# A change to a kernel

A Trainium2 kernel in raw Bass. Each change is traced through the code before it is run; then its result is given, and at the end why.

## The inputs

From the reference program:

~~~python
kernel_name = 'mk_flamingo_gated_d1_seqx_r8_3e94d3'
~~~

The reference program's inputs, by name, type and shape:

~~~text
x: float32 [8, 128, 128]
ctx_1024: float32 [8, 128, 128]
mask_BxS2_bk1: bool [8, 128]
mask_BxS2_bk0: bool [8, 128]
g_xattn: float32 [1]
g_ffn: float32 [1]
L0_ffn_Wfc_s: float32 [128, 512]
L0_ffn_bfc_s: float32 [512]
L0_ffn_Wproj_s: float32 [512, 128]
L0_ffn_bproj_s: float32 [128]
L0_ffn_Wr: float32 [128, 8]
L0_ffn_Wfc: float32 [8, 128, 512]
L0_ffn_bfc: float32 [8, 512]
L0_ffn_Wproj: float32 [8, 512, 128]
L0_ffn_bproj: float32 [8, 128]
~~~

## The kernel

This version passes the check below. Parts that the changes do not touch are left out, as marked.

~~~python
from contextlib import ExitStack
import concourse.bass as bass
from concourse import mybir
F32 = mybir.dt.float32
F32R = mybir.dt.float32r
BF16 = mybir.dt.bfloat16
U8 = mybir.dt.uint8
U32 = mybir.dt.uint32
ALU = mybir.AluOpType
ACT = mybir.ActivationFunctionType
AX_X = mybir.AxisListType.X
# ... lines 12 to 30 stand in the diff
    assert S == P and D == P and N == 512 and E % 2 == 0 and C == 4
    gates_dram = nc.dram_tensor("gates_scratch", (E, B * S), F32, kind="Internal").ap()
    with ExitStack() as ctx:
        def sb(name, shape, dt=F32):
            return ctx.enter_context(nc.sbuf_tensor(name, shape, dt))
        def sem(name):
            return ctx.enter_context(nc.semaphore(name))
        x_sb = sb("x_sb", [P, B, D])
# ... lines 39 to 41 left out
        xcT = sb("xcT", [P, B, S])
# ... lines 43 to 45 left out
        x2 = sb("x2", [P, B, D])
        x2n = sb("x2n", [P, B, D])
        tok_hi = sb("tok_hi", [P, HALVES, N], F32R)
        tok_lo = sb("tok_lo", [P, HALVES, N], F32R)
        stats = sb("stats", [P, B, 6])
        moments1 = sb("moments1", [P, B, 2])
# ... lines 52 to 57 stand in the diff
        smax = sb("smax", [P, B])
        neg_max = sb("neg_max", [P, B])
        denom = sb("denom", [P, B])
        inv_denom = sb("inv_denom", [P, B])
# ... lines 62 to 76 stand in the diff
        top_idx = sb("top_idx", [P, B, 8], U32)
        top_idx_f = sb("top_idx_f", [P, B, 2])
        logits_sb = sb("logits_sb", [P, B, E])
# ... lines 80 to 86 stand in the diff
        gatesT = sb("gatesT", [E, HALVES, N])
        raw = [sb(f"raw{s}", [P, 2 * HID]) for s in range(2)]
        fc_hi = [sb(f"fc_hi{s}", [P, HID], F32R) for s in range(2)]
        fc_lo = [sb(f"fc_lo{s}", [P, HID], F32R) for s in range(2)]
        pj_hi = [sb(f"pj_hi{s}", [P, HID], F32R) for s in range(2)]
        pj_lo = [sb(f"pj_lo{s}", [P, HID], F32R) for s in range(2)]
        bias = [sb(f"bias{s}", [P, C + 1]) for s in range(2)]
        gate_bc = [sb(f"gate_bc{s}", [P, HALVES * N]) for s in range(2)]
# ... lines 95 to 97 left out
        gated = sb("gated", [P, HALVES, N])
        acc = sb("acc", [P, HALVES, N])
        y = sb("y", [P, B, D])
        ps_h = [ctx.enter_context(nc.psum_tensor(f"ps_h{i}", [P, N], F32)) for i in range(4)]
        ps_o = [ctx.enter_context(nc.psum_tensor(f"ps_o{i}", [P, N], F32)) for i in range(HALVES)]
        ps_m = [ctx.enter_context(nc.psum_tensor(f"ps_m{i}", [P, N], F32)) for i in range(2)]
        ps_ctxT = [ps_m[0], ps_m[1]]
        ps_xcT = [ps_h[0], ps_h[1], ps_m[0]]
        ps_scores = [ps_o[0], ps_o[1], ps_m[1]]
        ps_probsT = [ps_h[2], ps_h[3], ps_o[0]]
        ps_att = [ps_h[0], ps_h[1], ps_o[1]]
        ps_tokT = [ps_h[2], ps_h[3], ps_m[0]]
        ps_logits = [ps_m[1][:, 0:BH * E], ps_m[0][:, 0:BH * E]]
# ... lines 111 to 117 stand in the diff
        out_stored = sem("out_stored")
        ident_zero, ident_ready, consts_ready = sem("ident_zero"), sem("ident_ready"), sem("consts_ready")
        ones_ready, mask_f_ready, neg_ready, warm_ready = sem("ones_ready"), sem("mask_f_ready"), sem("neg_ready"), sem("warm_ready")
# ... lines 121 to 127 stand in the diff
        probsT_ps, probsT_ready, att_ps, x2_ready = sem("probsT_ps"), sem("probsT_ready"), sem("att_ps"), sem("x2_ready")
# ... lines 129 to 137 stand in the diff
        def some(t, batches):
            return t[:, batches.start:batches.stop, :].rearrange("p b d -> p (b d)")
        def columns(ps, batches):
            return ps[:, 0:len(batches) * P]
# ... lines 142 to 144 left out
        def at_least(eng, s, value):
            if not isinstance(value, int) or value > 0:
                eng.wait_ge(s, value)
        block = ctx.enter_context(nc.Block())
        @block.sync
        def _(sp):
            def weights(slot, n):
                sp.dma_start(raw[slot][:, :], w_all[bass.ds(n, 1), :, :].rearrange("n p w -> (n p) w")).then_inc(w_in[slot], 16)
# ... lines 153 to 183 stand in the diff
            sp.wait_ge(out_stored, 16 * 3)
        @block.tensor
        def _(pe):
            def transposes(ps, src, batches, ready):
                for j, b in enumerate(batches):
                    last = nc.tensor.transpose(ps[:, j * P:(j + 1) * P], src[:, b, :], ident[:, :])
                last.then_inc(ready, 1)
# ... lines 191 to 194 left out
            def scores(part):
                pe.wait_ge(ctxT_ready, PARTS[part].start // BH + 1)
                pe.wait_ge(xcT_ready, part + 1)
                for j, b in enumerate(PARTS[part]):
                    last = nc.tensor.matmul(ps_scores[part][:, j * P:(j + 1) * P], xcT[:, b, :], ctxT[:, b, :],
                                            start=False, stop=(j == len(PARTS[part]) - 1))
                last.then_inc(scores_ps, 1)
            def probs_transposed(part):
                pe.wait_ge(probs_ready, part + 1)
                transposes(ps_probsT[part], probs, PARTS[part], probsT_ps)
            def attention(part):
                pe.wait_ge(probsT_ready, part + 1)
                pe.wait_ge(v_ready, PARTS[part].start // BH + 1)
                for j, b in enumerate(PARTS[part]):
                    last = nc.tensor.matmul(ps_att[part][:, j * P:(j + 1) * P], probsT[:, b, :], v_masked[:, b, :],
                                            start=True, stop=True)
                last.then_inc(att_ps, 1)
            def tokens_transposed(part):
                pe.wait_ge(x2n_ready, part + 1)
# ... lines 214 to 220 stand in the diff
            pe.wait_ge(ones_ready, 1)
            pe.wait_ge(neg_ready, 1)
# ... lines 223 to 227 left out
            scores(0)
            scores(1)
            pe.wait_ge(xc_ready, 3)
# ... lines 231 to 243 stand in the diff
                return nc.tensor.matmul(ps, w_lo, m_hi, start=False, stop=stop)
            def first_product(slot, h, c, g):
                at_least(pe, gelu_done, g - 3)
# ... lines 247 to 256 stand in the diff
                    o = ps_logits[h][:, b * E:(b + 1) * E]
                    cols = slice(b * P, (b + 1) * P)
                    last = three_passes(o, tok_hi[:, h, cols], tok_lo[:, h, cols], wr_hi[:, :], wr_lo[:, :], True, True)
                last.then_inc(logits_ps, 1)
            def gates_transposed(h):
                pe.wait_ge(gates_ready, h + 1)
                for b in range(BH):
                    last = nc.tensor.transpose(ps_gatesT[h][0:E, b * P:(b + 1) * P], gates[:, h * BH + b, :], ident[:, :])
# ... lines 265 to 329 stand in the diff
            act.wait_ge(warm_ready, 1)
            nc.scalar.activation(warm[:, 1:2], warm[:, 0:1], ACT.Exp)
            act.wait_ge(key_row_in, 16)
            nc.scalar.activation(neg_row[:, :], key_words[:, :].bitcast(U8), ACT.Copy, bias=MASK_NEG,
# ... lines 334 to 344 stand in the diff
                    last = nc.scalar.activation(probs[:, b, :], ps_scores[part][:, j * P:(j + 1) * P], ACT.Exp,
                                                bias=neg_max[:, b:b + 1], scale=exp_scale[:, b:b + 1], accum_out=denom[:, b:b + 1])
                last.then_inc(probs_ready, 1)
            def probs_evacuated(part):
# ... lines 349 to 384 stand in the diff
            def chain(ins):
                steps[0] += 1
                ins.then_inc(dve_step, 1)
                dve.wait_ge(dve_step, steps[0])
            def variance(src, batches, moments, var, ready):
# ... lines 390 to 396 left out
                nc.vector.tensor_scalar(var[:, cols], moments[:, cols, 1], LN_EPS, None, ALU.add).then_inc(ready, 1)
# ... lines 398 to 409 left out
            def row_scales(part):
                cols = slice(PARTS[part].start, PARTS[part].stop)
                dve.wait_ge(probs_ready, part + 1)
                chain(nc.vector.reciprocal(inv_denom[:, cols], denom[:, cols]))
                chain(nc.vector.tensor_tensor(row_scale[:, cols], inv_denom[:, cols], q_scale[:, cols], ALU.mult))
            def residual(part):
                dve.wait_ge(att_ps, part + 1)
                for j, b in enumerate(PARTS[part]):
                    last = nc.vector.scalar_tensor_tensor(x2[:, b, :], ps_att[part][:, j * P:(j + 1) * P],
                                                          row_scale[:, b:b + 1], x_sb[:, b, :], ALU.mult, ALU.add)
                last.then_inc(x2_ready, 1)
            def normalise(part):
                dve.wait_ge(rstd2_ready, part + 1)
                for b in PARTS[part]:
                    last = nc.vector.tensor_scalar(x2n[:, b, :], x2[:, b, :], moments2[:, b, 0:1], rstd[:, 1, b:b + 1],
                                                   ALU.subtract, ALU.mult)
                last.then_inc(x2n_ready, 1)
            def split_tokens(part):
                dve.wait_ge(tok_hi_ready, part + 1)
                nc.vector.tensor_tensor(tokens(tok_lo, PARTS[part]), columns(ps_tokT[part], PARTS[part]),
                                        tokens(tok_hi, PARTS[part]).bitcast(F32), ALU.subtract).then_inc(tok_ready, 1)
            nc.vector.memset(warm[:, :], 0.0).then_inc(warm_ready, 1)
            nc.vector.memset(ones_row[:, :], 1.0).then_inc(ones_ready, 1)
            dve.wait_ge(x_in[0], 16)
# ... lines 434 to 441 stand in the diff
            chain(nc.vector.tensor_scalar(exp_scale[:, 0:BH], rstd[:, 0, 0:BH], SCALE, None, ALU.mult))
            centre(PARTS[2])
            largest_score(0)
            largest_score(1)
            dve.wait_ge(rstd1_ready, 2)
            chain(nc.vector.tensor_scalar(exp_scale[:, BH:B], rstd[:, 0, BH:B], SCALE, None, ALU.mult))
# ... lines 448 to 487 stand in the diff
                chain(nc.vector.tensor_copy(some(logits_sb, range(h * BH, (h + 1) * BH)), ps_logits[h]))
# ... lines 489 to 550 stand in the diff
            dve.wait_ge(y_part_ready, 1)
            for j in range(2):
                batches = range(BH + j * BH // 2, BH + (j + 1) * BH // 2)
                dve.wait_ge(y_ps, 3 + j)
                nc.vector.scalar_tensor_tensor(some(y, batches), ps_h[j][:, j * N // 2:(j + 1) * N // 2], g_tanh[:, 1:2],
                                               some(y, batches), ALU.mult, ALU.add).then_inc(y_ready, 1)
        @block.gpsimd
        def _(pool):
            nc.gpsimd.memset(ident[:, :], 0.0).then_inc(ident_zero, 1)
            pool.wait_ge(ident_zero, 1)
            nc.gpsimd.affine_select(out=ident[:, :], in_=ident[:, :], compare_op=ALU.not_equal, fill=1.0,
# ... lines 562 to 571 stand in the diff
                pool.wait_ge(ctx_ld[h], 16)
                nc.gpsimd.tensor_tensor(v_masked[:, cols, :], ctx_sb[:, cols, :],
                                        mask_f[:, B + h * BH:B + (h + 1) * BH].rearrange("p (b o) -> p b o", o=1).to_broadcast([P, BH, D]),
                                        ALU.mult).then_inc(v_ready, 1)
# ... lines 576 to 578 left out
            def split(hi, lo, src, number):
                nc.gpsimd.tensor_scalar(hi[:, :], src, 1.0, 1.0, ALU.mult, ALU.mult).then_inc(hi_split, 1)
                pool.wait_ge(hi_split, number)
                return nc.gpsimd.tensor_tensor(lo[:, :], src, hi[:, :].bitcast(F32), ALU.subtract)
            def split_fc(slot, loads, n):
                pool.wait_ge(w_in[slot], loads)
                nc.gpsimd.tensor_copy(bias[slot][:, 0:C], biasT[:, bass.ds((C + 1) * n, C)])
                split(fc_hi[slot], fc_lo[slot], raw[slot][:, 0:HID], 2 * n + 1).then_inc(fc_ready, 1)
# ... lines 587 to 634 stand in the diff
    import concourse.bacc as bacc
    from concourse.bass_utils import run_bass_kernel_spmd
    P = 128
    q_mask, k_mask = np.asarray(mask_BxS2_bk1), np.asarray(mask_BxS2_bk0)
    w_fc = np.concatenate([np.asarray(L0_ffn_Wfc_s)[None], np.asarray(L0_ffn_Wfc)])
    w_pj = np.concatenate([np.asarray(L0_ffn_Wproj_s)[None], np.asarray(L0_ffn_Wproj)])
    b_fc = np.concatenate([np.asarray(L0_ffn_bfc_s)[None], np.asarray(L0_ffn_bfc)])
    b_pj = np.concatenate([np.asarray(L0_ffn_bproj_s)[None], np.asarray(L0_ffn_bproj)])
# ... lines 643 to 657 stand in the diff
            for name, a in arrays.items()]
# ... lines 659 to 662 left out
~~~

## The check

Each version is built for the chip and then run in the instruction-level simulator with its race detector on. The run must end, and the outputs must be finite and agree with the reference within bounds. A version can fail by a data race, a semaphore race, a deadlock, NaN or inf, wrong values, a read of memory that it has not written, or a refusal by the build. The simulator fills memory that was never written with NaN and refuses most reads of bytes that still belong to an earlier tile.

## Change 1, to the kernel above

~~~diff
--- before.py
+++ after.py
@@ -12,19 +12,25 @@
 LN_EPS = 1e-5
 MASK_NEG = -(2.0 ** 100)
 RING = 8
-WARM_UP = 16
+WARM_UP = 7
 LAG = 3
-def flamingo_gated_moe(nc, x, ctx_in, mask_cols, key_row, gains, w_all, bias_cols, Wr, out):
+def flamingo_gated_moe(nc, x, ctx_in, key_row, per_partition, w_all, out):
     B, S, D = x.shape
     E = w_all.shape[0] - 1
+    EXPERTS = E + 1
     P = 128
     HID = w_all.shape[2] // 2
     HALVES = 2
     BH = B // HALVES
     N = BH * S
     C = HID // P
-    PAIR = 2 * HALVES * C
-    FIRST = HALVES * C
+    OF_EXPERT = HALVES * C
+    PAIR = 2 * OF_EXPERT
+    PEELED = PAIR
+    LOOPS = (E - 2) // 2
+    CHUNKS = OF_EXPERT * EXPERTS
+    UNITS = HALVES * EXPERTS
+    FIRST_UNITS = [(0, 0), (1, 0), (0, 1), (1, 1)]
     SCALE = float(D) ** -0.5
     PARTS = [range(0, BH // 2), range(BH // 2, BH), range(BH, B)]
     HALF_PARTS = [2, 3]
@@ -52,6 +58,7 @@
         moments2 = sb("moments2", [P, B, 2])
         var_eps = sb("var_eps", [P, 2, B])
         rstd = sb("rstd", [P, 2, B])
+        minus_mean = sb("minus_mean", [P, BH])
         minus_half = sb("minus_half", [P, BH])
         exp_scale = sb("exp_scale", [P, B])
         warm = sb("warm", [P, 2])
@@ -62,15 +69,18 @@
         row_scale = sb("row_scale", [P, B])
         ident = sb("ident", [P, P])
         ones_row = sb("ones_row", [1, P], BF16)
-        mask_words = sb("mask_words", [P, 2 * B // 4], U32)
+        MASK_W = 2 * B // 4
+        BIAS_W = (E + 1) * (C + 1)
+        small = sb("small", [P, MASK_W + BIAS_W + E + 2], U32)
+        masks_u8 = small[:, 0:MASK_W].bitcast(U8)
+        biasT = small[:, MASK_W:MASK_W + BIAS_W].bitcast(F32)
+        wr_raw = small[:, MASK_W + BIAS_W:MASK_W + BIAS_W + E].bitcast(F32)
+        g_raw = small[:, MASK_W + BIAS_W + E:MASK_W + BIAS_W + E + 2].bitcast(F32)
         mask_f = sb("mask_f", [P, 2 * B])
         key_words = sb("key_words", [1, B * S // 4], U32)
         neg_row = sb("neg_row", [1, B * S], BF16)
         q_scale = sb("q_scale", [P, B])
-        g_raw = sb("g_raw", [P, 2])
         g_tanh = sb("g_tanh", [P, 2])
-        biasT = sb("biasT", [P, (E + 1) * (C + 1)])
-        wr_raw = sb("wr_raw", [P, E])
         wr_hi = sb("wr_hi", [P, E], F32R)
         wr_lo = sb("wr_lo", [P, E], F32R)
         top = sb("top", [P, B, 8])
@@ -80,7 +90,7 @@
         top_diff = sb("top_diff", [P, B])
         top_tanh = sb("top_tanh", [P, B])
         gate_top = sb("gate_top", [P, 2, B])
-        expert_id = sb("expert_id", [P, BH, E])
+        expert_id = sb("expert_id", [P, E])
         pick1 = sb("pick1", [P, B, E])
         pick2 = sb("pick2", [P, B, E])
         gates = sb("gates", [P, B, E])
@@ -111,7 +121,7 @@
         ps_gatesT = [ps_m[1], ps_m[0]]
         x_in = [sem(f"x_in{h}") for h in range(HALVES)]
         ctx_ld = [sem(f"ctx_ld{h}") for h in range(HALVES)]
-        masks_in, key_row_in, g_in, bias_in, wr_in = sem("masks_in"), sem("key_row_in"), sem("g_in"), sem("bias_in"), sem("wr_in")
+        key_row_in, small_in = sem("key_row_in"), sem("small_in")
         w_in = [sem(f"w_in{s}") for s in range(2)]
         gate_in = [sem(f"gate_in{s}") for s in range(2)]
         gates_stored = sem("gates_stored")
@@ -121,7 +131,7 @@
         g_ready, wr_ready = sem("g_ready"), sem("wr_ready")
         var1_ready, rstd1_ready = sem("var1_ready"), sem("rstd1_ready")
         ctxT_ps, ctxT_ready, v_ready = sem("ctxT_ps"), sem("ctxT_ready"), sem("v_ready")
-        logits_ps, diff_ready, tanh_ready, gates_ready = sem("logits_ps"), sem("diff_ready"), sem("tanh_ready"), sem("gates_ready")
+        logits_ps, top_ready, index_ready, tanh_ready, picks_ready, gates_ready = sem("logits_ps"), sem("top_ready"), sem("index_ready"), sem("tanh_ready"), sem("picks_ready"), sem("gates_ready")
         gatesT_ps, gatesT_ready = sem("gatesT_ps"), sem("gatesT_ready")
         xc_ready, xcT_ps, xcT_ready = sem("xc_ready"), sem("xcT_ps"), sem("xcT_ready")
         scores_ps, neg_max_ready, probs_ready = sem("scores_ps"), sem("neg_max_ready"), sem("probs_ready")
@@ -129,9 +139,10 @@
         var2_ready, rstd2_ready, x2n_ready = sem("var2_ready"), sem("rstd2_ready"), sem("x2n_ready")
         tokT_ps, tok_hi_ready, tok_ready = sem("tokT_ps"), sem("tok_hi_ready"), sem("tok_ready")
         dve_step = sem("dve_step")
+        pool_step = sem("pool_step")
         hi_split, fc_ready, pj_ready = sem("hi_split"), sem("fc_ready"), sem("pj_ready")
         fc_done, gelu_done, hi_cast, lo_done, pj_done = sem("fc_done"), sem("gelu_done"), sem("hi_cast"), sem("lo_done"), sem("pj_done")
-        gated_done, acc_added, acc_last = sem("gated_done"), sem("acc_added"), sem("acc_last")
+        gated_done, acc_added = sem("gated_done"), sem("acc_added")
         y_ps, y_part_ready, y_ready = sem("y_ps"), sem("y_part_ready"), sem("y_ready")
         def half(t, h):
             return t[:, h * BH:(h + 1) * BH, :]
@@ -153,31 +164,36 @@
             def gate(slot, e):
                 row = gates_dram[bass.ds(e, 1), :]
                 sp.dma_start(gate_bc[slot][:, :], row.to_broadcast([P, B * S])).then_inc(gate_in[slot], 16)
-            for h in range(HALVES):
-                sp.dma_start(half(x_sb, h), x[h * BH:(h + 1) * BH, :, :].rearrange("b p d -> p b d")).then_inc(x_in[h], 16)
+            sp.dma_start(half(x_sb, 0), x[0:BH, :, :].rearrange("b p d -> p b d")).then_inc(x_in[0], 16)
+            sp.dma_start(small[:, :], per_partition).then_inc(small_in, 16)
+            sp.dma_start(half(x_sb, 1), x[BH:B, :, :].rearrange("b p d -> p b d")).then_inc(x_in[1], 16)
             weights(1, 0)
-            sp.dma_start(biasT[:, :], bias_cols).then_inc(bias_in, 16)
             weights(0, 1)
             sp.wait_ge(pj_ready, 1)
             weights(1, 2)
+            sp.wait_ge(pj_ready, 2)
+            weights(0, 3)
             for h in range(HALVES):
+                cols = slice(h * N, (h + 1) * N)
                 sp.wait_ge(gatesT_ready, h + 1)
-                sp.dma_start(gates_dram[:, h * N:(h + 1) * N], gatesT[:, h, :]).then_inc(gates_stored, 16)
-            sp.wait_ge(gates_stored, 16 * HALVES)
-            def expert_pair(it, more):
-                sp.wait_ge(gated_done, 4 * it + 1)
-                gate(0, 2 * it)
-                if more:
-                    sp.wait_ge(pj_ready, 2 * it + 2)
-                    weights(0, 2 * it + 3)
-                sp.wait_ge(gated_done, 4 * it + 2)
+                sp.dma_start(gates_dram[:, cols], gatesT[:, h, :]).then_inc(gates_stored, 16)
+                sp.wait_ge(gates_stored, 16 * (h + 1))
+                sp.dma_start(gate_bc[0][:, cols], gates_dram[0:1, cols].to_broadcast([P, N])).then_inc(gate_in[0], 16)
+            def expert_pair(it, last):
+                sp.wait_ge(gated_done, 4 * it + 3)
                 gate(1, 2 * it + 1)
-                if more:
-                    sp.wait_ge(pj_ready, 2 * it + 3)
-                    weights(1, 2 * it + 4)
-            with sp.Fori(0, E // 2 - 1) as it:
-                expert_pair(it, True)
-            expert_pair(E // 2 - 1, False)
+                sp.wait_ge(pj_ready, 2 * it + 3)
+                weights(1, 2 * it + 4)
+                sp.wait_ge(gated_done, 4 * it + 4)
+                gate(0, 2 * it + 2)
+                if not last:
+                    sp.wait_ge(pj_ready, 2 * it + 4)
+                    weights(0, 2 * it + 5)
+            with sp.Fori(0, LOOPS - 1) as it:
+                expert_pair(it, False)
+            expert_pair(LOOPS - 1, True)
+            sp.wait_ge(gated_done, UNITS - 2)
+            gate(1, E - 1)
             for n, (a, b) in enumerate([(0, BH), (BH, BH + BH // 2), (BH + BH // 2, B)]):
                 sp.wait_ge(y_ready, n + 1)
                 sp.dma_start(out[a:b, :, :].rearrange("b p d -> p b d"), y[:, a:b, :]).then_inc(out_stored, 16)
@@ -214,7 +230,7 @@
                 transposes(ps_tokT[part], x2n, PARTS[part], tokT_ps)
             pe.wait_ge(ident_ready, 1)
             for _ in range(WARM_UP):
-                nc.tensor.transpose(ps_h[3][:, 0:P], ident[:, :], ident[:, :])
+                nc.tensor.matmul(ps_h[3][:, 0:P], ident[:, :], ident[:, :], start=True, stop=True)
             for h in range(HALVES):
                 pe.wait_ge(ctx_ld[h], 16)
                 transposes(ps_ctxT[h], ctx_sb, range(h * BH, (h + 1) * BH), ctxT_ps)
@@ -231,13 +247,11 @@
             pe.wait_ge(ctxT_ready, 2)
             transposes(ps_xcT[2], xc, PARTS[2], xcT_ps)
             masked_keys(2)
-            scores(2)
             probs_transposed(0)
             probs_transposed(1)
             attention(0)
             attention(1)
-            probs_transposed(2)
-            attention(2)
+            scores(2)
             def three_passes(ps, w_hi, w_lo, m_hi, m_lo, start, stop):
                 nc.tensor.matmul(ps, w_hi, m_hi, start=start, stop=False)
                 nc.tensor.matmul(ps, w_hi, m_lo, start=False, stop=False)
@@ -247,10 +261,10 @@
                 cols = slice(c * P, (c + 1) * P)
                 three_passes(ps_h[c][:, :], fc_hi[slot][:, cols], fc_lo[slot][:, cols],
                              tok_hi[:, h, :], tok_lo[:, h, :], True, True).then_inc(fc_done, 1)
-            def second_product(slot, h, c, g, r):
+            def second_product(slot, bank, c, g, r):
                 pe.wait_ge(lo_done, g + 1)
                 cols = slice(c * P, (c + 1) * P)
-                three_passes(ps_o[h][:, :], pj_hi[slot][:, cols], pj_lo[slot][:, cols],
+                three_passes(ps_o[bank][:, :], pj_hi[slot][:, cols], pj_lo[slot][:, cols],
                              hid_hi[:, r, :], hid_lo[:, r, :], c == 0, c == C - 1).then_inc(pj_done, 1)
             def logits(h):
                 for b in range(BH):
@@ -265,65 +279,71 @@
                 last.then_inc(gatesT_ps, 1)
             tokens_transposed(0)
             tokens_transposed(1)
-            pe.wait_ge(fc_ready, 1)
-            for g in range(FIRST):
-                h, c = g // C, g % C
-                if c == 0:
+            probs_transposed(2)
+            for g in range(PEELED):
+                number, h = FIRST_UNITS[g // C]
+                if g % C == 0:
                     pe.wait_ge(tok_ready, HALF_PARTS[h])
+                    pe.wait_ge(fc_ready, number + 1)
                 if g == 0:
                     pe.wait_ge(x2_ready, 2)
-                first_product(1, h, c, g)
+                first_product((number + 1) % 2, h, g % C, g)
+                if g == 0:
+                    attention(2)
                 if g == 1:
-                    tokens_transposed(2)
-                if g == LAG:
-                    pe.wait_ge(pj_ready, 1)
-                if g == LAG + C:
-                    pe.wait_ge(x2_ready, 3)
-                if g >= LAG:
-                    second_product(1, (g - LAG) // C, (g - LAG) % C, g - LAG, (g - LAG) % RING)
-                if g == 3:
                     pe.wait_ge(wr_ready, 1)
                     logits(0)
-                if g == 4:
+                if g >= LAG:
+                    j = g - LAG
+                    number = FIRST_UNITS[j // C][0]
+                    if j % C == 0:
+                        pe.wait_ge(pj_ready, number + 1)
+                        pe.wait_ge(x2_ready, 3)
+                        at_least(pe, gated_done, j // C - 1)
+                    second_product((number + 1) % 2, j // C % 2, j % C, j, j % RING)
+                if g == 5:
+                    tokens_transposed(2)
+                if g == 6:
+                    gates_transposed(0)
+                if g == 8:
                     logits(1)
-                if g >= FIRST - HALVES:
-                    gates_transposed(g - FIRST + HALVES)
-            with pe.Fori(0, E // 2) as it:
-                for k in range(PAIR):
-                    g = PAIR * it + (FIRST + k)
-                    slot, h, c = k // FIRST, k // C % HALVES, k % C
-                    if k % FIRST == 0:
-                        pe.wait_ge(fc_ready, 2 * it + (2 + slot))
+                if g == 13:
+                    gates_transposed(1)
+            def expert_chunks(number, first_k, it, last_k):
+                for k in range(first_k, last_k):
+                    g = PAIR * it + (PEELED + k)
+                    slot, h, c = 1 - k // OF_EXPERT, k // C % HALVES, k % C
+                    if k % OF_EXPERT == 0:
+                        pe.wait_ge(fc_ready, number + (1 + k // OF_EXPERT))
                     first_product(slot, h, c, g)
                     j = k - LAG
-                    if j % FIRST == 0:
-                        pe.wait_ge(pj_ready, 2 * it + (2 + slot))
+                    if j % OF_EXPERT == 0:
+                        pe.wait_ge(pj_ready, number + (1 + j // OF_EXPERT))
                     if j % C == 0:
-                        pe.wait_ge(gated_done, 4 * it + (1 + j // C))
-                    second_product(j // FIRST % 2, j // C % HALVES, j % C, g - LAG, j % RING)
-            total = FIRST + PAIR * (E // 2)
-            for g in range(total - LAG, total):
+                        pe.wait_ge(gated_done, 4 * it + (3 + j // C))
+                    second_product(1 - j // OF_EXPERT if j >= 0 else 0, j // C % 2, j % C, g - LAG, j % RING)
+            with pe.Fori(0, LOOPS) as it:
+                expert_chunks(2 * it + 2, 0, it, PAIR)
+            expert_chunks(E, 0, LOOPS, OF_EXPERT)
+            for g in range(CHUNKS - LAG, CHUNKS):
                 second_product(1, 1, g % C, g, g % RING)
             def back(ps, src, cols, done):
                 for j in range(cols.start // P, cols.stop // P):
                     last = nc.tensor.transpose(ps[:, j * P:(j + 1) * P], src[:, j * P:(j + 1) * P], ident[:, :])
                 last.then_inc(done, 1)
             pe.wait_ge(gatesT_ready, HALVES)
-            pe.wait_ge(acc_added, 2 * E + 1)
+            pe.wait_ge(acc_added, UNITS - 1)
             back(ps_m[1], acc[:, 1, :], slice(0, N), y_ps)
-            pe.wait_ge(acc_added, 2 * E + 2)
+            pe.wait_ge(acc_added, UNITS)
             back(ps_m[0], acc[:, 0, :], slice(0, N), y_ps)
             for j in range(2):
-                pe.wait_ge(gated_done, 2 * E + 2 + j)
+                pe.wait_ge(gated_done, UNITS + j)
                 back(ps_h[j], gated[:, 1, :], slice(j * N // 2, (j + 1) * N // 2), y_ps)
         @block.scalar
         def _(act):
             act.dma_start(half(ctx_sb, 0), ctx_in[0:BH, :, :].rearrange("b p d -> p b d")).then_inc(ctx_ld[0], 16)
             act.dma_start(key_words[:, :], key_row).then_inc(key_row_in, 16)
             act.dma_start(half(ctx_sb, 1), ctx_in[BH:B, :, :].rearrange("b p d -> p b d")).then_inc(ctx_ld[1], 16)
-            act.dma_start(mask_words[:, :], mask_cols).then_inc(masks_in, 16)
-            act.dma_start(g_raw[:, :], gains.to_broadcast([P, 2])).then_inc(g_in, 16)
-            act.dma_start(wr_raw[:, :], Wr).then_inc(wr_in, 16)
             def evacuate(dst, ps, full, done):
                 act.wait_ge(full[0], full[1])
                 nc.scalar.activation(dst, ps, ACT.Copy).then_inc(done, 1)
@@ -334,11 +354,8 @@
                                  scale=-MASK_NEG).then_inc(neg_ready, 1)
             for h in range(HALVES):
                 evacuate(some(ctxT, range(h * BH, (h + 1) * BH)), ps_ctxT[h][:, :], (ctxT_ps, h + 1), ctxT_ready)
-            for part, batches in enumerate(PARTS):
-                evacuate(some(xcT, batches), columns(ps_xcT[part], batches), (xcT_ps, part + 1), xcT_ready)
-                if part == 1:
-                    act.wait_ge(g_in, 16)
-                    nc.scalar.activation(g_tanh[:, :], g_raw[:, :], ACT.Tanh).then_inc(g_ready, 1)
+            def scores_operand(part):
+                evacuate(some(xcT, PARTS[part]), columns(ps_xcT[part], PARTS[part]), (xcT_ps, part + 1), xcT_ready)
             def exponentials(part):
                 act.wait_ge(neg_max_ready, part + 1)
                 for j, b in enumerate(PARTS[part]):
@@ -349,36 +366,51 @@
                 evacuate(some(probsT, PARTS[part]), columns(ps_probsT[part], PARTS[part]), (probsT_ps, part + 1), probsT_ready)
             def tokens_rounded(part):
                 evacuate(tokens(tok_hi, PARTS[part]), columns(ps_tokT[part], PARTS[part]), (tokT_ps, part + 1), tok_hi_ready)
+            scores_operand(0)
+            scores_operand(1)
+            act.wait_ge(small_in, 16)
+            nc.scalar.activation(g_tanh[:, :], g_raw, ACT.Tanh).then_inc(g_ready, 1)
             exponentials(0)
             exponentials(1)
             probs_evacuated(0)
             probs_evacuated(1)
+            scores_operand(2)
             exponentials(2)
-            probs_evacuated(2)
-            nc.scalar.activation(warm[:, 1:2], warm[:, 0:1], ACT.Gelu_apprx_tanh)
             tokens_rounded(0)
             tokens_rounded(1)
-            def gelu(slot, h, c, g, r):
+            probs_evacuated(2)
+            def gelu(slot, c, g, r):
                 act.wait_ge(fc_done, g + 1)
                 at_least(act, pj_done, g - RING + 1)
                 if c % 2 == 0:
                     nc.scalar.activation(hid_hi[:, r, :], ps_h[c][:, :], ACT.Gelu_apprx_tanh, bias=bias[slot][:, c:c + 1])
                 nc.scalar.activation(hid[:, r, :], ps_h[c][:, :], ACT.Gelu_apprx_tanh,
                                      bias=bias[slot][:, c:c + 1]).then_inc(gelu_done, 1)
-            for g in range(FIRST):
-                gelu(1, g // C, g % C, g, g % RING)
-                if g == 1:
+            def gates_evacuated(h):
+                evacuate(gatesT[:, h, :], ps_gatesT[h][0:E, :], (gatesT_ps, h + 1), gatesT_ready)
+            def top_tanhs(h):
+                act.wait_ge(top_ready, h + 1)
+                cols = slice(h * BH, (h + 1) * BH)
+                nc.scalar.activation(top_tanh[:, cols], top_diff[:, cols], ACT.Tanh, scale=0.5).then_inc(tanh_ready, 1)
+            for g in range(PEELED):
+                number = FIRST_UNITS[g // C][0]
+                gelu((number + 1) % 2, g % C, g, g % RING)
+                if g == 3:
+                    top_tanhs(0)
+                if g == 5:
                     tokens_rounded(2)
-                if g >= FIRST - 3 and g < FIRST - 1:
-                    h = g - FIRST + 3
-                    act.wait_ge(diff_ready, h + 1)
-                    nc.scalar.activation(top_tanh[:, h * BH:(h + 1) * BH], top_diff[:, h * BH:(h + 1) * BH], ACT.Tanh,
-                                         scale=0.5).then_inc(tanh_ready, 1)
-            for h in range(HALVES):
-                evacuate(gatesT[:, h, :], ps_gatesT[h][0:E, :], (gatesT_ps, h + 1), gatesT_ready)
-            with act.Fori(0, E // 2) as it:
-                for k in range(PAIR):
-                    gelu(k // FIRST, k // C % HALVES, k % C, PAIR * it + (FIRST + k), k % RING)
+                if g == 6:
+                    gates_evacuated(0)
+                if g == 10:
+                    top_tanhs(1)
+                if g == 13:
+                    gates_evacuated(1)
+            def expert_chunks(it, last_k):
+                for k in range(last_k):
+                    gelu(1 - k // OF_EXPERT, k % C, PAIR * it + (PEELED + k), k % RING)
+            with act.Fori(0, LOOPS) as it:
+                expert_chunks(it, PAIR)
+            expert_chunks(LOOPS, OF_EXPERT)
         @block.vector
         def _(dve):
             steps = [0]
@@ -434,8 +466,8 @@
             variance(x_sb, range(0, BH), moments1, var_eps[:, 0, :], var1_ready)
             centre(PARTS[0])
             centre(PARTS[1])
-            dve.wait_ge(masks_in, 16)
-            nc.vector.tensor_copy(mask_f[:, :], mask_words[:, :].bitcast(U8)).then_inc(mask_f_ready, 1)
+            dve.wait_ge(small_in, 16)
+            nc.vector.tensor_copy(mask_f[:, :], masks_u8).then_inc(mask_f_ready, 1)
             dve.wait_ge(x_in[1], 16)
             variance(x_sb, range(BH, B), moments1, var_eps[:, 0, :], var1_ready)
             dve.wait_ge(rstd1_ready, 1)
@@ -448,40 +480,37 @@
             dve.wait_ge(g_ready, 1)
             dve.wait_ge(mask_f_ready, 1)
             chain(nc.vector.tensor_scalar(q_scale[:, :], mask_f[:, 0:B], g_tanh[:, 0:1], None, ALU.mult))
-            dve.wait_ge(wr_in, 16)
-            chain(nc.vector.tensor_copy(wr_hi[:, :], wr_raw[:, :]))
-            nc.vector.tensor_tensor(wr_lo[:, :], wr_raw[:, :], wr_hi[:, :].bitcast(F32), ALU.subtract).then_inc(wr_ready, 1)
-            largest_score(2)
+            chain(nc.vector.tensor_copy(wr_hi[:, :], wr_raw))
+            nc.vector.tensor_tensor(wr_lo[:, :], wr_raw, wr_hi[:, :].bitcast(F32), ALU.subtract).then_inc(wr_ready, 1)
             for part in range(2):
                 row_scales(part)
             for part in range(2):
                 residual(part)
                 dve.wait_ge(x2_ready, part + 1)
                 variance(x2, PARTS[part], moments2, var_eps[:, 1, :], var2_ready)
+            largest_score(2)
             normalise(0)
             normalise(1)
-            row_scales(2)
-            residual(2)
             split_tokens(0)
             split_tokens(1)
-            dve.wait_ge(x2_ready, 3)
-            variance(x2, PARTS[2], moments2, var_eps[:, 1, :], var2_ready)
-            normalise(2)
-            def lower_part(c, g, r):
+            def lower_part(c, g, casts, r):
                 dve.wait_ge(gelu_done, g + 1)
                 at_least(dve, pj_done, g - RING + 1)
                 if c % 2:
                     nc.vector.tensor_copy(hid_hi[:, r, :], hid[:, r, :]).then_inc(hi_cast, 1)
-                    dve.wait_ge(hi_cast, (g - c) // 2 + c // 2 + 1 if isinstance(g, int) else hi_count(g))
+                    dve.wait_ge(hi_cast, casts + 1)
                 nc.vector.tensor_tensor(hid_lo[:, r, :], hid[:, r, :], hid_hi[:, r, :].bitcast(F32),
                                         ALU.subtract).then_inc(lo_done, 1)
-            def gate_unit(slot, h, u, loads):
+            def gate_unit(slot, h, u, bank, loads, pieces=1):
                 dve.wait_ge(pj_done, 4 * u + 4)
                 if loads is not None:
                     dve.wait_ge(gate_in[slot], loads)
                 at_least(dve, acc_added, u)
-                nc.vector.scalar_tensor_tensor(gated[:, h, :], ps_o[h][:, :], bias[slot][:, C:C + 1],
-                                               gate_bc[slot][:, h * N:(h + 1) * N], ALU.add, ALU.mult).then_inc(gated_done, 1)
+                for j in range(pieces):
+                    cols = slice(j * N // pieces, (j + 1) * N // pieces)
+                    nc.vector.scalar_tensor_tensor(gated[:, bank, cols], ps_o[bank][:, cols], bias[slot][:, C:C + 1],
+                                                   gate_bc[slot][:, h * N + cols.start:h * N + cols.stop],
+                                                   ALU.add, ALU.mult).then_inc(gated_done, 1)
             def top_two(h):
                 cols = slice(h * BH, (h + 1) * BH)
                 dve.wait_ge(logits_ps, h + 1)
@@ -489,62 +518,46 @@
                 for b in range(h * BH, (h + 1) * BH):
                     last = nc.vector.max(top[:, b, :], logits_sb[:, b, :])
                 chain(last)
-                nc.vector.tensor_tensor(top_diff[:, cols], top[:, cols, 0], top[:, cols, 1], ALU.subtract).then_inc(diff_ready, 1)
+                nc.vector.tensor_tensor(top_diff[:, cols], top[:, cols, 0], top[:, cols, 1], ALU.subtract).then_inc(top_ready, 1)
                 for b in range(h * BH, (h + 1) * BH):
                     last = nc.vector.max_index(top_idx[:, b, :], top[:, b, :], logits_sb[:, b, :])
                 chain(last)
-                chain(nc.vector.tensor_copy(top_idx_f[:, cols, :], top_idx[:, cols, 0:2]))
-                for pick, k in ((pick1, 0), (pick2, 1)):
-                    last = nc.vector.tensor_tensor(half(pick, h), expert_id[:, :, :],
-                                                   top_idx_f[:, cols, k:k + 1].to_broadcast([P, BH, E]), ALU.is_equal)
-                chain(last)
-            def route(h):
-                cols = slice(h * BH, (h + 1) * BH)
-                dve.wait_ge(tanh_ready, h + 1)
-                nc.vector.tensor_scalar(gate_top[:, 0, cols], top_tanh[:, cols], 0.5, 0.5, ALU.mult, ALU.add)
-                chain(nc.vector.tensor_scalar(gate_top[:, 1, cols], top_tanh[:, cols], -0.5, 0.5, ALU.mult, ALU.add))
-                for pick, k in ((pick1, 0), (pick2, 1)):
-                    last = nc.vector.tensor_tensor(half(pick, h), half(pick, h),
-                                                   gate_top[:, k, cols].rearrange("p (b o) -> p b o", o=1).to_broadcast([P, BH, E]),
-                                                   ALU.mult)
-                chain(last)
-                nc.vector.tensor_tensor(half(gates, h), half(pick1, h), half(pick2, h), ALU.add).then_inc(gates_ready, 1)
+                nc.vector.tensor_copy(top_idx_f[:, cols, :], top_idx[:, cols, 0:2]).then_inc(index_ready, 1)
             dve.wait_ge(consts_ready, 1)
-            for g in range(FIRST):
-                lower_part(g % C, g, g % RING)
-                if g == 1:
+            for g in range(PEELED):
+                lower_part(g % C, g, g // 2, g % RING)
+                if g == 0:
+                    row_scales(2)
+                    residual(2)
+                    dve.wait_ge(x2_ready, 3)
+                    variance(x2, PARTS[2], moments2, var_eps[:, 1, :], var2_ready)
+                if g == 2:
+                    top_two(0)
+                if g == 6:
                     split_tokens(2)
-                if g == 3:
-                    top_two(0)
-                if g == 4:
+                    gate_unit(1, 0, 0, 0, None)
+                if g == 9:
                     top_two(1)
-                if g == 5:
-                    route(0)
-                if g == 6:
-                    route(1)
-                    gate_unit(1, 0, 0, None)
-            with dve.Fori(0, E // 2) as it:
-                for k in range(PAIR):
-                    g = PAIR * it + (FIRST + k)
-                    def hi_count(_g, k=k):
-                        return PAIR // 2 * it + (FIRST // 2 + k // 2 + 1)
-                    lower_part(k % C, g, k % RING)
+                if g == 12:
+                    gate_unit(0, 0, 1, 1, 16)
+                if g == 14:
+                    gate_unit(1, 1, 2, 0, None)
+            def expert_chunks(it, last_k):
+                for k in range(last_k):
+                    lower_part(k % C, PAIR * it + (PEELED + k), PAIR // 2 * it + (PEELED + k) // 2, k % RING)
                     if k % C == 2:
-                        j = k - LAG - (C - 1)
-                        slot, h = j // FIRST % 2, j // C % HALVES
-                        u = 4 * it + (FIRST // C + j // C)
-                        gate_unit(slot, h, u, 16 * it + (16 if slot == 0 else 16 if j >= 0 else 0) if j >= 0 else None)
+                        j = k - (C + 2)
+                        slot, h = (1 - j // OF_EXPERT, j // C % HALVES) if j >= 0 else (0, 1)
+                        loads = 16 * it + (32 if j < 0 else 16 if slot else 48)
+                        gate_unit(slot, h, 4 * it + (4 + j // C), h, loads)
+            with dve.Fori(0, LOOPS) as it:
+                expert_chunks(it, PAIR)
+            expert_chunks(LOOPS, OF_EXPERT)
             half_1 = range(BH, B)
             dve.wait_ge(y_ps, 1)
             nc.vector.scalar_tensor_tensor(some(y, half_1), ps_m[1][:, :], g_tanh[:, 1:2], some(x2, half_1),
                                            ALU.mult, ALU.add).then_inc(y_part_ready, 1)
-            dve.wait_ge(pj_done, FIRST + PAIR * (E // 2))
-            dve.wait_ge(gate_in[1], 16 * (E // 2))
-            dve.wait_ge(acc_added, 2 * E + 1)
-            for j in range(2):
-                cols = slice(j * N // 2, (j + 1) * N // 2)
-                nc.vector.scalar_tensor_tensor(gated[:, 1, cols], ps_o[1][:, cols], bias[1][:, C:C + 1],
-                                               gate_bc[1][:, N + cols.start:N + cols.stop], ALU.add, ALU.mult).then_inc(gated_done, 1)
+            gate_unit(1, 1, UNITS - 1, 1, 16 * (LOOPS + 1), pieces=2)
             dve.wait_ge(y_ps, 2)
             nc.vector.scalar_tensor_tensor(some(y, range(0, BH)), ps_m[0][:, :], g_tanh[:, 1:2], some(x2, range(0, BH)),
                                            ALU.mult, ALU.add).then_inc(y_ready, 1)
@@ -562,10 +575,23 @@
                                     base=0, pattern=[[-1, P]], channel_multiplier=1).then_inc(ident_ready, 1)
             nc.gpsimd.memset(minus_half[:, :], -0.5).then_inc(ident_zero, 1)
             pool.wait_ge(ident_zero, 2)
+            for h in range(HALVES):
+                last = nc.gpsimd.memset(acc[:, h, :], 0.0)
+            last.then_inc(acc_added, 1)
+            nc.gpsimd.memset(gate_bc[1][:, :], 1.0)
+            for e in range(E):
+                last = nc.gpsimd.memset(expert_id[:, e:e + 1], float(e))
+            last.then_inc(consts_ready, 1)
+            steps = [0]
+            def chain(ins):
+                steps[0] += 1
+                ins.then_inc(pool_step, 1)
+                pool.wait_ge(pool_step, steps[0])
             def inverse_std(k, batches, var_ready, count, ready):
                 cols = slice(batches.start, batches.stop)
                 pool.wait_ge(var_ready, count)
-                nc.gpsimd.tensor_tensor(rstd[:, k, cols], var_eps[:, k, cols], minus_half[:, 0:len(batches)], ALU.pow).then_inc(ready, 1)
+                return nc.gpsimd.tensor_tensor(rstd[:, k, cols], var_eps[:, k, cols], minus_half[:, 0:len(batches)],
+                                               ALU.pow).then_inc(ready, 1)
             def masked_values(h):
                 cols = slice(h * BH, (h + 1) * BH)
                 pool.wait_ge(mask_f_ready, 1)
@@ -587,48 +613,78 @@
             def split_pj(slot, n):
                 nc.gpsimd.tensor_copy(bias[slot][:, C:C + 1], biasT[:, bass.ds((C + 1) * n + C, 1)])
                 split(pj_hi[slot], pj_lo[slot], raw[slot][:, HID:2 * HID], 2 * n + 2).then_inc(pj_ready, 1)
-            def add_unit(h, u):
+            def add_unit(h, u, bank):
                 pool.wait_ge(gated_done, u + 1)
-                at_least(pool, acc_added, u)
-                nc.gpsimd.tensor_tensor(acc[:, h, :], acc[:, h, :], gated[:, h, :], ALU.add).then_inc(acc_added, 1)
-            pool.wait_ge(bias_in, 16)
+                pool.wait_ge(acc_added, u + 1)
+                nc.gpsimd.tensor_tensor(acc[:, h, :], acc[:, h, :], gated[:, bank, :], ALU.add).then_inc(acc_added, 1)
+            def normalise(part):
+                batches = PARTS[part]
+                cols = slice(batches.start, batches.stop)
+                inverse_std(1, batches, var2_ready, part + 1, rstd2_ready)
+                chain(nc.gpsimd.tensor_scalar(minus_mean[:, :], moments2[:, cols, 0], -1.0, 1.0, ALU.mult, ALU.mult))
+                pool.wait_ge(rstd2_ready, part + 1)
+                for j, b in enumerate(batches):
+                    last = nc.gpsimd.tensor_scalar(x2n[:, b, :], x2[:, b, :], minus_mean[:, j:j + 1], rstd[:, 1, b:b + 1],
+                                                   ALU.add, ALU.mult)
+                last.then_inc(x2n_ready, 1)
+            def route(h):
+                cols = slice(h * BH, (h + 1) * BH)
+                pool.wait_ge(tanh_ready, h + 1)
+                pool.wait_ge(index_ready, h + 1)
+                nc.gpsimd.tensor_scalar(gate_top[:, 0, cols], top_tanh[:, cols], 0.5, 0.5, ALU.mult, ALU.add)
+                chain(nc.gpsimd.tensor_scalar(gate_top[:, 1, cols], top_tanh[:, cols], -0.5, 0.5, ALU.mult, ALU.add))
+                for b in range(h * BH, (h + 1) * BH):
+                    for k, pick in enumerate((pick1, pick2)):
+                        last = nc.gpsimd.tensor_scalar(pick[:, b, :], expert_id[:, :], top_idx_f[:, b, k:k + 1],
+                                                       gate_top[:, k, b:b + 1], ALU.is_equal, ALU.mult)
+                chain(last)
+                nc.gpsimd.tensor_tensor(half(gates, h), half(pick1, h), half(pick2, h), ALU.add).then_inc(gates_ready, 1)
+            pool.wait_ge(small_in, 16)
             split_fc(1, 16, 0)
             masked_values(1)
             inverse_std(1, PARTS[0], var2_ready, 1, rstd2_ready)
             inverse_std(1, PARTS[1], var2_ready, 2, rstd2_ready)
             split_pj(1, 0)
-            inverse_std(1, PARTS[2], var2_ready, 3, rstd2_ready)
-            nc.gpsimd.memset(gate_bc[1][:, :], 1.0)
-            for h in range(HALVES):
-                last = nc.gpsimd.memset(acc[:, h, :], 0.0)
-            last.then_inc(acc_added, 1)
-            for e in range(E):
-                last = nc.gpsimd.memset(expert_id[:, :, e:e + 1], float(e))
-            last.then_inc(consts_ready, 1)
             split_fc(0, 16, 1)
+            normalise(2)
+            route(0)
             split_pj(0, 1)
-            pool.wait_ge(acc_added, 1)
-            add_unit(0, 0)
-            def expert_pair(it, more):
-                pool.wait_ge(fc_done, PAIR * it + FIRST)
-                pool.wait_ge(gelu_done, PAIR * it + FIRST)
-                split_fc(1, 16 * it + 32, 2 * it + 2)
-                add_unit(1, 4 * it + 1)
-                pool.wait_ge(pj_done, PAIR * it + FIRST)
-                split_pj(1, 2 * it + 2)
-                add_unit(0, 4 * it + 2)
-                if more:
-                    pool.wait_ge(fc_done, PAIR * it + 2 * FIRST)
-                    pool.wait_ge(gelu_done, PAIR * it + 2 * FIRST)
-                    split_fc(0, 16 * it + 32, 2 * it + 3)
-                add_unit(1, 4 * it + 3)
-                if more:
-                    pool.wait_ge(pj_done, PAIR * it + 2 * FIRST)
-                    split_pj(0, 2 * it + 3)
-                add_unit(0, 4 * it + 4)
-            with pool.Fori(0, E // 2 - 1) as it:
-                expert_pair(it, True)
-            expert_pair(E // 2 - 1, False)
+            add_unit(0, 0, 0)
+            route(1)
+            pool.wait_ge(fc_done, 3 * C)
+            pool.wait_ge(gelu_done, 3 * C)
+            split_fc(1, 32, 2)
+            add_unit(0, 1, 1)
+            add_unit(1, 2, 0)
+            pool.wait_ge(pj_done, 3 * C)
+            split_pj(1, 2)
+            pool.wait_ge(fc_done, 4 * C)
+            pool.wait_ge(gelu_done, 4 * C)
+            split_fc(0, 32, 3)
+            add_unit(1, 3, 1)
+            pool.wait_ge(pj_done, 4 * C)
+            split_pj(0, 3)
+            def expert_pair(it, last):
+                add_unit(0, 4 * it + 4, 0)
+                pool.wait_ge(fc_done, PAIR * it + (PEELED + OF_EXPERT))
+                pool.wait_ge(gelu_done, PAIR * it + (PEELED + OF_EXPERT))
+                split_fc(1, 16 * it + 48, 2 * it + 4)
+                add_unit(1, 4 * it + 5, 1)
+                pool.wait_ge(pj_done, PAIR * it + (PEELED + OF_EXPERT))
+                split_pj(1, 2 * it + 4)
+                add_unit(0, 4 * it + 6, 0)
+                if not last:
+                    pool.wait_ge(fc_done, PAIR * it + (PEELED + PAIR))
+                    pool.wait_ge(gelu_done, PAIR * it + (PEELED + PAIR))
+                    split_fc(0, 16 * it + 48, 2 * it + 5)
+                add_unit(1, 4 * it + 7, 1)
+                if not last:
+                    pool.wait_ge(pj_done, PAIR * it + (PEELED + PAIR))
+                    split_pj(0, 2 * it + 5)
+            with pool.Fori(0, LOOPS - 1) as it:
+                expert_pair(it, False)
+            expert_pair(LOOPS - 1, True)
+            add_unit(0, UNITS - 2, 0)
 def kernel(x, ctx_1024, mask_BxS2_bk1, mask_BxS2_bk0, g_xattn, g_ffn, L0_ffn_Wfc_s, L0_ffn_bfc_s, L0_ffn_Wproj_s,
            L0_ffn_bproj_s, L0_ffn_Wr, L0_ffn_Wfc, L0_ffn_bfc, L0_ffn_Wproj, L0_ffn_bproj):
     import numpy as np
@@ -643,15 +699,19 @@
     n, hid, d = w_pj.shape
     w_pj = w_pj.reshape(n, hid // P, P, d).transpose(0, 2, 1, 3).reshape(n, P, hid)
     bias_cols = np.concatenate([b_fc.reshape(n, hid // P, P), b_pj[:, None, :]], axis=1).transpose(2, 0, 1)
+    words = np.uint32
+    per_partition = np.concatenate([
+        np.ascontiguousarray(np.concatenate([q_mask, k_mask]).T).view(words),
+        np.ascontiguousarray(bias_cols).reshape(P, -1).view(words),
+        np.ascontiguousarray(L0_ffn_Wr).view(words),
+        np.tile(np.concatenate([np.asarray(g_xattn), np.asarray(g_ffn)]), (P, 1)).view(words),
+    ], axis=1)
     arrays = {
         "x": np.ascontiguousarray(x),
         "ctx_in": np.ascontiguousarray(ctx_1024),
-        "mask_cols": np.ascontiguousarray(np.concatenate([q_mask, k_mask]).T).view(np.uint32),
-        "key_row": np.ascontiguousarray(k_mask).reshape(1, -1).view(np.uint32),
-        "gains": np.concatenate([np.asarray(g_xattn), np.asarray(g_ffn)])[None],
+        "key_row": np.ascontiguousarray(k_mask).reshape(1, -1).view(words),
+        "per_partition": per_partition,
         "w_all": np.ascontiguousarray(np.concatenate([w_fc, w_pj], axis=2)),
-        "bias_cols": np.ascontiguousarray(bias_cols).reshape(P, -1),
-        "Wr": np.ascontiguousarray(L0_ffn_Wr),
     }
     nc = bacc.Bacc("TRN2", target_bir_lowering=False, num_devices=1)
     args = [nc.dram_tensor(f"in_{name}", a.shape, mybir.dt.from_np(a.dtype), kind="ExternalInput").ap()
~~~

### Trace

1. Hunks in order.
- Header: WARM_UP 7; OF_EXPERT=8, PAIR=16, PEELED=16, LOOPS=(E-2)/2, FIRST_UNITS = (0,h0),(1,h0),(0,h1),(1,h1).
- Tensors: `minus_mean`, `small` with bitcast views, `expert_id` [P,E].
- Semaphores: `small_in`, `top_ready`, `index_ready`, `picks_ready` (unused), `pool_step`; `diff_ready`, `acc_last` and the separate load semaphores go.
- SP: new load order, gates stored and broadcast per half into `gate_bc[0]`, new loop.
- PE: plain matmul warm-up, `scores(2)` after `attention(1)`, 16 peeled chunks, unit banks.
- ACT, DVE, Pool: matching reorders; `normalise(2)` and `route` move to Pool.
- Host: `per_partition` array.

2. Numbers. C=4, RING=8, LAG=3, BH=4 (N=512, S=128), B=8. PARTS = 0-1, 2-3, 4-7. Unit u uses bank u%2 of ps_o in the peel: u0 (expert 0, h0) bank 0, u1 (expert 1, h0) bank 1, u2 (expert 0, h1) bank 0, u3 (expert 1, h1) bank 1. In the loop u=4it+4.. has h=u%2 and bank=h, again u%2. Consistent.

3. Weight slots. Expert 0 is in slot 1, expert 1 in slot 0; `(number + 1) % 2` gives 1, 0. Loop k 0-7: slot 1, expert 2it+2; k 8-15: slot 0, expert 2it+3. SP loads weights(1,2) after pj_ready 1 and weights(0,3) after pj_ready 2, counts 32 each. Loop it=0: weights(1,4) after pj_ready>=3, weights(0,5) after pj_ready>=4. Pool's split_fc(1, 16it+48, 2it+4): w_in[1] has 16 for 0, 32 for 2, 48 for 4. Slot 0: 1, 3, 5 at 16, 32, 48. The last iteration loads 2(LOOPS-1)+4 = E, the last weight set (E+1 sets). Closed.

4. Does raw get overwritten before its reader is done? pj_ready n+1 comes from the lo subtraction of split_pj, issued after the hi pass, which waits on hi_split. Is the bias copy on Pool complete too? It reads biasT and not raw. But fc's read of raw: fc lo pass incremented fc_ready, and Pool completions run in queue order per core; SP waits only on pj_ready. The passing code used the same semaphore, and the instruction completes over all eight cores in issue order per core, so a later completion implies the earlier ones. Closed.

5. Pool slot overwrite: split_fc(1,32,2) waits fc_done 12 and gelu_done 12. Expert 0's chunks are g 0-3 and 8-11, so 12 covers them. The same helper writes bias[1][0:4], read by gelu g≤11: covered. split_fc(0,32,3) waits 16: chunks 4-7, 12-15. split_pj(1,2) waits pj_done 12: units 0 and 2 are chunks 0-3, 8-11, covered; it writes bias[1][C], read by gate_unit 0 and 2 on DVE; add_unit(1,2,0) ahead waited gated_done 3. split_pj(0,3) follows add_unit(1,3,1), gated_done 4, covering units 1 and 3. Loop: split_fc(1, .., 2it+4) waits 16it+24; split_pj(1) after add_unit u=4it+5, which covers units 4it+4 and 4it+5 on slot 1. split_pj(0) after add_unit 4it+7. Closed.

6. hi_split numbers: 2n+1, 2n+2 in order n: fc0 1, pj0 2, fc1 3, pj1 4, fc2 5, pj2 6, fc3 7, pj3 8; the program order is the same. `hi_split` is fed only by split. Closed.

7. Pool order deadlock test. Pool: split_fc0, masked_values(1), rstd2 for parts 0, 1, split_pj0, split_fc1, normalise(2), route(0), split_pj1, add_unit 0, route(1). normalise(2) needs var2_ready 3, from DVE after residual(2) at g=0: needs lower_part(0), gelu 0, fc_done 1. PE issues first_product g=0 (needs fc_ready 1, tok_ready 2, x2_ready 2), then attention(2), which waits probsT_ready 3. ACT's probs_evacuated(2) precedes the gelus and needs probsT_ps 3; PE issued probs_transposed(2) before g=0, needing probs_ready 3 from exponentials(2), needing neg_max 3, which DVE's largest_score(2) gives after the residuals of parts 0, 1, needing scores_ps 3. scores(2) needs xcT_ready 3: ACT's scores_operand(2) follows probs_evacuated(1), which needs probsT_ps 2, before attention. No cycle.

8. tokens_rounded(0/1) on ACT sits before probs_evacuated(2): needs tokT_ps 1, 2, from x2n_ready 1, 2, from DVE normalise(0/1) after largest_score(2), which needs scores_ps 3, issued by PE before tokens_transposed. PE's probs_transposed(2) comes after tokens_transposed(1) and needs probs_ready 3, before tokens_rounded on ACT. No cycle.

9. PSUM banks there. ps_scores[2]=ps_m[1] with masked_keys(2) seeding it (start=False in scores), previously ctxT's h=1 bank; ctxT_ready 2 waited earlier. ps_probsT[2]=ps_o[0], previously ps_scores[0] read by exponentials(0); probs_transposed(2) waits probs_ready 3. ps_att[2]=ps_o[1], previously scores[1]; covered also. ps_tokT[0/1]=ps_h[2], ps_h[3], previously probsT 0/1, covered by probsT_ready 2. ps_tokT[2]=ps_m[0], previously ps_xcT[2], read by ACT before xcT_ready 3, which scores(2) waited on. ps_att[0/1]=ps_h[0], ps_h[1]: previously xcT 0/1, read before xcT_ready 2.

10. first_product(0) writes ps_h[0]: waits x2_ready 2 at g==0, so residual(0,1) read att. g=1 writes ps_h[1], same. g=2 writes ps_h[2], read by tokens_rounded and split_tokens(0); tok_ready 2 waited at g=0. Is `tokens_transposed(2)` at g=5 safe in ps_m[0]? ps_logits[1] = ps_m[0] also, at g=8; ps_gatesT[0]=ps_m[1], ps_logits[0]=ps_m[1].

11. logits(0) at g=1 writes ps_m[1], last holding scores[2], read by exponentials(2) and largest_score(2); probs_ready 3 waited by probs_transposed(2), and neg_max_ready precedes it. Good. tok_hi half 0 rounding and tok_lo are ready by tok_ready 2.

12. logits(1) at g=8 writes ps_m[0] and reads tok half 1. g=8 has number 0, h=1, g%C==0, so `pe.wait_ge(tok_ready, HALF_PARTS[h])` = 3: split_tokens(2) has read ps_m[0], tok_hi_ready 3 preceding. Good. gates_transposed(0) at g=6 into ps_m[1]: waits gates_ready 1, from Pool route(0), needing top_tanh(0), index_ready 1, after top_two(0) evacuated ps_logits[0] through chain. Closed. gates_transposed(1) at g=13 into ps_m[0]: gates_ready 2, after top_two(1)'s copy.

13. Deadlock around gates_transposed(0) at PE g=6. Route(0) precedes split_pj1 on Pool and needs tanh_ready 1: ACT top_tanhs(0) after gelu 3, needing fc_done 4. DVE top_two(0) after lower_part(2), needing gelu 2 and logits_ps 1. Route also sits behind normalise(2), var2_ready 3 at DVE g=0. PE g=4 needs fc_ready 2: split_fc(0,16,1) precedes normalise(2). Second products from g=3 need pj_ready 1, x2_ready 3 (DVE g=0). `tokens_transposed(2)` at g=5 needs x2n_ready 3 from normalise(2): fine. g=5 also runs second_product j=2, needing lo_done 3: DVE lower_part(2) precedes top_two(0). first_product g=6 needs gelu_done 3. ACT g=5 gelu then tokens_rounded(2); gelu 6; gates_evacuated(0). DVE g=6: lower_part(6) needs gelu 6, then split_tokens(2), then gate_unit 0 with pj_done 4: j=3 issued at PE g=6, before gates_transposed(0). second_product j=3 needs lo_done 4. j=4 at PE g=7 needs pj_ready 2: split_pj1 after route(0). Good. PE g=7 first_product needs gelu_done 4.

14. DVE at g=6 gate_unit(…, loads None) reads gate_bc[1], memset 1.0 on Pool, covered by `dve.wait_ge(consts_ready, 1)`. acc_added 0 → at_least skipped. PE j=8 (g=11) first write of ps_o[0] again: `at_least(pe, gated_done, 2 - 1)` =1: unit 0 read. j=12: gated_done 2. j=0,4: values -1, 0, skipped. ps_o[1] for j=4: att[2] read, x2_ready 3 waited. Good. In the loop j%C==0: j=0 means unit u=4it+4, waits 4it+3, units ≤4it+2. j=-3..-1 is unit 4it+3 started before. Good.

15. DVE g=12 gate_unit(0,0,1,1,16): gate_in[0] ≥16. SP's dmas: gates_stored h=0 then gate_bc[0][:, 0:512] inc 16; h=1 inc 16 → 32. Can 16 be met by a mixture? The second DMA is issued only after gatesT_ready 2 and gates_stored 32; it is not ordered with the first one's completion by any wait on gate_in[0]. DMA completions are not FIFO: the Trainium skill's DMA page says that two DMAs in flight sharing one semaphore let a wait ≥16 pass before the first has landed.

16. Is the second ordered some other way? gatesT_ready 2 comes from ACT gates_evacuated(1) at ACT g=13, after gelu 13 and gatesT_ps 2. PE gates_transposed(1) at g=13 needs gates_ready 2, from Pool route(1). Pool's route(1) follows add_unit(0,0,0), needing gated_done 1 only. DVE gate_unit 1 is at DVE g=12. Does ACT gelu(13) need DVE beyond its gate_unit 1? PE g=13's j=10 needs lo_done 11, and j=8 needs gated_done 1. ACT gelu g=13 needs pj_done 6. first_product 13 needs gelu_done 10. None needs gated_done 2; j=12 at g=15 is the first, after gates_transposed(1). So the first broadcast and the second are unordered, and the wait at 16 precedes nothing that gates the second.

17. Does the same pattern stand with the old code? The old wait on `gates_stored` was 32 for two DMAs, a full total, which mixes harmlessly. Here SP waits `gates_stored` 16 before the second store, ordered. For gate_in[0] in contrast, increment 2 can overlap the wait for 16. This is a wait that different increments can meet: the second's engines may post +1 while the first's are still outstanding. Whether the checker flags it depends on whether it treats these as unordered. Both are on one SP queue, but the skill says completion there is not FIFO per issuing engine.

18. Are the other DMA semaphores the same? w_in[0]: weights(0,1) then weights(0,3) after pj_ready 2, which follows Pool's wait at 16. Ordered. gate_in[1]: gate(1,2it+1) after gated_done 4it+3; loads at it: j<0 (unit 4it+3) waits 16it+32 on gate_in[0], slot 0; u=4it+4, 4it+5 slot 1 wait 16it+16; u=4it+6 slot 0 waits 16it+48. gate(0,2it+2) after gated_done 4it+4, which itself waited 16it+32. gate(1) of the next trip after gated_done 4it+7, past the waits. So only the peeled pair is exposed. gate(1, E-1) after UNITS-2=2E, tail waits 16(LOOPS+1); E/2 loads. Good.

19. Other places: Pool `add_unit` waits acc_added u+1 with memset +1; DVE gate_unit waits acc_added u: unit u-1 counts u+1, so u means unit u-2 done, the bank's earlier user. The Pool neighbours memset ident and affine_select order through ident_zero. `normalise` on Pool reads rstd after rstd2_ready; pow output 16 partitions per core, also waited. gate_bc[1] memset before SP's gate(1,1): gated_done 3 follows consts_ready. y tail: gate_unit pieces give gated_done UNITS and UNITS+1, matching PE. The ps_m[1] tail use follows gatesT_ready 2, waited. DVE `casts` + 1 is g//2+1 for odd g: g=1 → 1, g=3 → 2; loop 8it+(16+k)//2+1. Good. row_scales(2) uses chain, ordered.

20. Weighing. Slots, banks and the loop counts close; no cycle appears. The one open place is `gate_unit(0, 0, 1, 1, 16)` against two broadcast DMAs on `gate_in[0]`, the second issued with no wait on the first's completion or on DVE's wait. Values would mostly be right in practice, but the detector should see that wait satisfied by either DMA's increments. The forecast is a semaphore race on `gate_in[0]`.

Verdict before the run: it fails with a semaphore race (chance of passing: 22 in 100).

### Result

The version failed with a semaphore race.

~~~text
SemaphoreRace: SP (I-68) increments semaphore 108:gate_in0 from 16 to 32 and is not ordered after DVE (I-1121)'s wait for it >= 16, which can be met by SP (I-64) (incremented it to 16) and also by this update: on hardware the wait may pass after either.
~~~

## Trying a fix

Steps 15 to 17 found it: I-64 and I-68 are SP's broadcasts of halves 0 and 1 on `gate_in[0]`, and I-1121 is DVE's unit-1 wait for 16. The second broadcast must follow the first's completion, so SP waits for 16 before issuing it.

~~~diff
--- before.py
+++ after.py
@@ -179,4 +179,5 @@
                 sp.dma_start(gates_dram[:, cols], gatesT[:, h, :]).then_inc(gates_stored, 16)
                 sp.wait_ge(gates_stored, 16 * (h + 1))
+                at_least(sp, gate_in[0], 16 * h)
                 sp.dma_start(gate_bc[0][:, cols], gates_dram[0:1, cols].to_broadcast([P, N])).then_inc(gate_in[0], 16)
             def expert_pair(it, last):
~~~

At `h` = 1 SP waits for `gate_in[0]` at 16, so the increment to 32 follows the one that DVE's wait counts. At `h` = 0 `at_least` emits nothing. The new wait depends only on an issued DMA whose store is complete, so it adds no cycle. Later loads on `gate_in[0]` follow `gated_done` 4, hence DVE's wait for 32. A second fault hidden by the first is the remaining risk. Chance of passing: 85 in 100.

The patched version passed the check.

The pass confirms the order that `at_least(sp, gate_in[0], 16 * h)` adds; it does not test a chip, on which the patched version was not run. This cures the fault. It gives up the overlap of the two broadcasts; the second store still overlaps the first broadcast. Another place to mend is `gate_unit(0, 0, 1, 1, 16)`, which could wait on a semaphore of the first half's own.

## Why change 1 failed

The rule is that an increment which a wait for at least a count does not count, but which could help to meet it, must be ordered after that wait, or after the increments that it counts. The Trainium skill's DMA page gives the hardware side: engines finish independently, so DMAs in flight on one semaphore can fill the count together. Before the change one broadcast loaded the whole row, and the next followed `gated_done` of units past that wait. On a chip, unit 1 might read columns 0:512 of `gate_bc[0]` before they land (not run).

The trace in hindsight. Steps 15 and 16 decided it and hold: they found the two broadcasts with the wait between them, then followed what gates the second. Step 17 left open whether the checker would object to two DMAs of one SP queue; the message settles it. Step 20's remark that values would mostly be right is a guess, which no run shows. The other semaphore counts recounted in steps 3 and 18 hold. Steps 6, 9 and 11 lean partly on left-out lines: 576 to 578, masked_keys and largest_score. The trace named no second fault, and the patched version's pass showed none.

To carry over. When a change splits one DMA load into pieces that increment the same semaphore, and a consumer waits for the first piece's count alone, check that the next piece is issued only after that wait or after the first piece has completed; otherwise give the first piece its own semaphore.
